# A change to a kernel

A Trainium2 kernel in Tile. Each change is traced through the code before it is run; then its result is given, and at the end why.

## The kernel

This version passes the check below. Lines that stand in the diff are not repeated here, as marked.

~~~python
import math
from contextlib import ExitStack
import concourse.bass as bass
import concourse.tile as tile
from concourse import mybir
from concourse.masks import make_identity
from concourse._compat import with_exitstack
F32 = mybir.dt.float32
BF16 = mybir.dt.bfloat16
I32 = mybir.dt.int32
AF = mybir.ActivationFunctionType
ALU = mybir.AluOpType
AX = mybir.AxisListType
PSUM = bass.MemoryType.PSUM
EPS = 1e-5
Q = 127.0
MAGIC = 12582912.0
RSQRT_SEED = float(0x5F3759DF)
@with_exitstack
def xattn_ffn_kernel(
    ctx: ExitStack,
    tc: tile.TileContext,
    x: bass.AP,
    cT: bass.AP,
    wq: bass.AP,
    wk: bass.AP,
    wv: bass.AP,
    wo: bass.AP,
    gq: bass.AP,
    gk: bass.AP,
    w1T: bass.AP,
    b1: bass.AP,
    w2T: bass.AP,
    b2: bass.AP,
    out: bass.AP,
):
    nc = tc.nc
    P = 128
    B, S, C = x.shape
    CC, SK = cT.shape[1:]
    INNER = wq.shape[1]
# ... lines 42 to 61 stand in the diff
    def mm_tile(name):
# ... lines 63 to 83 stand in the diff
        j = small.tile([P, 16], I32, tag="rs_j", name="rs_j")[:rows, :n]
        t = small.tile([P, 16], F32, tag="rs_t", name="rs_t")[:rows, :n]
        u = small.tile([P, 16], F32, tag="rs_u", name="rs_u")[:rows, :n]
        nc.vector.tensor_scalar(a, ss, scale, EPS, ALU.mult, ALU.add)
        nc.vector.tensor_single_scalar(i, a.bitcast(I32), 1, ALU.logical_shift_right)
        nc.vector.tensor_scalar(j, i, -1.0, RSQRT_SEED, ALU.mult, ALU.add)
        g = j.bitcast(F32)
        for _ in range(3):
            nc.vector.scalar_tensor_tensor(t, g, -0.5, g, ALU.mult, ALU.mult)
            nc.vector.tensor_tensor(u, t, a, ALU.mult)
            nc.vector.scalar_tensor_tensor(y, u, 1.5, g, ALU.add, ALU.mult)
            g = y
    def layernorm_stats(src, mv):
# ... lines 97 to 126 stand in the diff
            in_=srcT[i * n_k * P : (i + 1) * n_k * P, :].rearrange("(k p) n -> p k n", p=P),
        )
        return st
    def weight_absmax(srcT, width, i, pm, absmax, tag):
        st = weight_piece(srcT, width, i, f"{tag}_max")
        nc.vector.tensor_reduce(pm[:, i : i + 1], st, AX.X, ALU.max, apply_absolute_value=True)
        if i == NP - 1:
            pm1 = small.tile([P, 1], F32, tag="pm1", name=f"pm1_{tag}")
            nc.vector.tensor_reduce(pm1, pm, AX.X, ALU.max)
# ... lines 136 to 142 stand in the diff
        (w1T, F, absw1, w1q.rearrange("p k n -> p (k n)"), "w1"),
        (w2T, C, absw2, w2q.rearrange("p k n -> p (k n)"), "w2"),
    ):
        pm = const.tile([P, NP], F32, name=f"pm_{tag}")
        for i in range(NP):
# ... lines 148 to 454 stand in the diff
    from concourse.bass_utils import run_bass_kernel_spmd
    given = {
        "x": inputs["x"],
        "ctxT": np.asarray(inputs["ctx_1024"]).transpose(0, 2, 1),
        "wq": inputs["L0_xattn_Wq"],
        "wk": inputs["L0_xattn_Wk"],
        "wv": inputs["L0_xattn_Wv"],
        "wo": inputs["L0_xattn_Wo"],
        "gq": inputs["L0_xattn_gq"],
        "gk": inputs["L0_xattn_gk"],
        "w1T": np.asarray(inputs["L0_ffn_W1"]).T,
        "b1": inputs["L0_ffn_B1"],
        "w2T": np.asarray(inputs["L0_ffn_W2"]).T,
        "b2": inputs["L0_ffn_B2"],
    }
    nc = bacc.Bacc("TRN2", target_bir_lowering=False, num_devices=1)
    arrays, args = {}, []
    for name, a in given.items():
        a = np.ascontiguousarray(a)
        arrays[f"in_{name}"] = a
        args.append(nc.dram_tensor(f"in_{name}", a.shape, mybir.dt.from_np(a.dtype), kind="ExternalInput").ap())
    shape = np.shape(inputs["x"])
    args.append(nc.dram_tensor("out_0", shape, F32, kind="ExternalOutput").ap())
    with tile.TileContext(nc) as tc:
        xattn_ffn_kernel(tc, *args)
    r = run_bass_kernel_spmd(nc, [arrays], core_ids=[0])
    return r.results[0]["out_0"]
~~~

## The check

Each version is built for the chip and then run in the instruction-level simulator with its race detector on. The run must end, and the outputs must be finite and agree with the reference within bounds. A version can fail by a data race, a semaphore race, a deadlock, NaN or inf, wrong values, a read of memory that it has not written, or a refusal by the build. The simulator fills memory that was never written with NaN and refuses most reads of bytes that still belong to an earlier tile. Tile gives a tile its slot at its first write; tiles of one tag take their slots in the order in which the code first writes them, while other ready work may be reordered; a deadlock over slots is found when the kernel is built.

## Change 1, to the kernel above

~~~diff
--- before.py
+++ after.py
@@ -42,20 +42,22 @@
     D = gq.shape[0]
     F = w1T.shape[1]
     KC, KCC, KF = C // P, CC // P, F // P
-    HG = 2
+    HG = 4
     NG = INNER // (HG * D)
     GW = HG * D
     NJ = 3
     SJ = SK // NJ
-    T = B * S
-    TH = T // 2
-    BH = B // 2
     BP = 2
+    NPAIR = B // BP
+    TP = BP * S
     NW = 512
     PIECE = 2048
     NP = KC * F // PIECE
     const = ctx.enter_context(tc.tile_pool(name="const", bufs=1))
-    small = ctx.enter_context(tc.tile_pool(name="small", bufs=4))
+    small = ctx.enter_context(tc.tile_pool(name="small", bufs=3))
+    wpool = ctx.enter_context(tc.tile_pool(name="wpool", bufs=1))
+    work = ctx.enter_context(tc.tile_pool(name="work", bufs=2))
+    ffn = ctx.enter_context(tc.tile_pool(name="ffn", bufs=1))
     ps_mm = ctx.enter_context(tc.tile_pool(name="ps_mm", bufs=3, space=PSUM))
     ps_tr = ctx.enter_context(tc.tile_pool(name="ps_tr", bufs=2, space=PSUM))
     ps_sc = ctx.enter_context(tc.tile_pool(name="ps_sc", bufs=3, space=PSUM))
@@ -63,21 +65,24 @@
         return ps_mm.tile([P, NW], F32, tag="mm", name=name)
     def tr_tile(name):
         return ps_tr.tile([P, NW], F32, tag="tr", name=name)
+    def trh_tile(name):
+        return ps_tr.tile([P, 2 * NW], BF16, tag="tr", name=name)
     ident = const.tile([P, P], F32, name="ident")
     make_identity(nc, ident)
+    ident_h = const.tile([P, P], BF16, name="ident_h")
+    nc.vector.tensor_copy(ident_h, ident)
     ones = const.tile([P, 1], F32, name="ones")
     nc.vector.memset(ones, 1.0)
     neg_magic = const.tile([P, 1], F32, name="neg_magic")
     nc.vector.memset(neg_magic, -MAGIC)
-    cT_sb = const.tile([P, B, KCC, SK], F32, name="cT_sb")
-    c_sb = const.tile([SJ, B, NJ, CC], F32, name="c_sb")
-    aT = const.tile([P, KC, T], F32, name="aT")
     gq_sb = const.tile([D, 1], F32, name="gq_sb")
     gk_sb = const.tile([D, 1], F32, name="gk_sb")
     w1q = const.tile([P, KC, F], BF16, name="w1q")
     w2q = const.tile([P, KF, C], BF16, name="w2q")
     absw1 = const.tile([P, 1], F32, name="absw1")
     absw2 = const.tile([P, 1], F32, name="absw2")
+    b1_sb = const.tile([S, F], F32, name="b1_sb")
+    b2_sb = const.tile([S, C], F32, name="b2_sb")
     def rsqrt(y, ss, rows, n, scale):
         a = small.tile([P, 16], F32, tag="rs_a", name="rs_a")[:rows, :n]
         i = small.tile([P, 16], I32, tag="rs_i", name="rs_i")[:rows, :n]
@@ -97,30 +102,40 @@
         st = small.tile([S, 6], F32, tag="bn", name="bn")
         nc.vector.bn_stats(out=st, in_=src)
         nc.vector.bn_aggr(out=mv, in_=st)
-    def quantize(t, src, absmax, rows):
+    def quant_scale(absmax, rows):
         s = small.tile([P, 1], F32, tag="qs", name="qs")[:rows]
         nc.vector.reciprocal(s, absmax)
         nc.vector.tensor_scalar(s, s, Q, None, ALU.mult)
-        nc.vector.tensor_scalar(t, src, s, MAGIC, ALU.mult, ALU.add)
-        nc.vector.tensor_scalar(t, t, MAGIC + Q, MAGIC - Q, ALU.min, ALU.max)
-    attn_pools = ExitStack()
-    wpool = attn_pools.enter_context(tc.tile_pool(name="wpool", bufs=2))
-    work = attn_pools.enter_context(tc.tile_pool(name="work", bufs=2))
-    stage = attn_pools.enter_context(tc.tile_pool(name="stage", bufs=1))
-    xnT = work.tile([P, KC, T], F32, name="xnT", bufs=1)
-    def load_group(g):
-        cols = bass.ts(g, GW)
+        return s
+    def load_wq(g):
         wq_t = wpool.tile([P, KC, GW], F32, tag="wq", name=f"wq_{g}")
-        wk_t = wpool.tile([P, KCC, GW], F32, tag="wk", name=f"wk_{g}")
+        nc.sync.dma_start(
+            out=wq_t, in_=wq[:, bass.ts(g % NG, GW)].rearrange("(k p) n -> p k n", p=P)
+        )
+        return wq_t
+    def load_wk(g):
+        wk_t = wpool.tile([P, KCC, GW], F32, tag="wk", name=f"wk_{g}", bufs=2)
+        nc.sync.dma_start(
+            out=wk_t, in_=wk[:, bass.ts(g % NG, GW)].rearrange("(k p) n -> p k n", p=P)
+        )
+        return wk_t
+    def load_wvo(g):
+        cols = bass.ts(g % NG, GW)
         wv_t = wpool.tile([P, KCC, GW], F32, tag="wv", name=f"wv_{g}")
         wo_t = wpool.tile([P, HG, C], F32, tag="wo", name=f"wo_{g}")
-        nc.sync.dma_start(out=wq_t, in_=wq[:, cols].rearrange("(k p) n -> p k n", p=P))
-        nc.sync.dma_start(out=wk_t, in_=wk[:, cols].rearrange("(k p) n -> p k n", p=P))
         nc.sync.dma_start(out=wv_t, in_=wv[:, cols].rearrange("(k p) n -> p k n", p=P))
         nc.sync.dma_start(out=wo_t, in_=wo[cols, :].rearrange("(h p) c -> p h c", p=P))
-        return wq_t, wk_t, wv_t, wo_t
+        return wv_t, wo_t
+    def load_ctx(b):
+        t = work.tile([P, KCC, SK], F32, tag="cT", name=f"cT_{b}", bufs=3)
+        nc.sync.dma_start(out=t, in_=cT[b].rearrange("(k p) s -> p k s", p=P))
+        return t
+    def load_x(p):
+        t = work.tile([S, BP, C], F32, tag="x2", name=f"x2_{p}")
+        nc.sync.dma_start(out=t, in_=x[p * BP : (p + 1) * BP].rearrange("b s c -> s b c"))
+        return t
     def weight_piece(srcT, width, i, tag):
-        st = stage.tile([P, PIECE], F32, tag="stage", name=f"stage_{tag}_{i}")
+        st = ffn.tile([P, PIECE], F32, tag="hid", name=f"stage_{tag}_{i}")
         n_k = PIECE // width
         nc.sync.dma_start(
             out=st.rearrange("p (k n) -> p k n", n=width),
@@ -136,7 +151,8 @@
             nc.gpsimd.partition_all_reduce(absmax, pm1, P, bass.bass_isa.ReduceOp.max)
     def weight_quantize(srcT, width, i, absmax, dst, tag):
         st = weight_piece(srcT, width, i, f"{tag}_q")
-        quantize(st, st, absmax, P)
+        nc.vector.tensor_scalar(st, st, quant_scale(absmax, P), MAGIC, ALU.mult, ALU.add)
+        nc.vector.tensor_scalar(st, st, MAGIC + Q, MAGIC - Q, ALU.min, ALU.max)
         nc.scalar.activation(dst[:, bass.ts(i, PIECE)], st, AF.Identity, bias=neg_magic)
     weight_jobs = []
     for srcT, width, absmax, dst, tag in (
@@ -148,307 +164,342 @@
             weight_jobs.append(lambda a=(srcT, width, i, pm, absmax, tag): weight_absmax(*a))
         for i in range(NP):
             weight_jobs.append(lambda a=(srcT, width, i, absmax, dst, tag): weight_quantize(*a))
-    def first_layernorm(x_t, b0):
-        n = x_t.shape[1]
-        mv = small.tile([S, n, 2], F32, tag="mv", name=f"mv_{b0}")
-        for i in range(n):
+    def first_layernorm(p, x_t):
+        mv = small.tile([S, BP, 2], F32, tag="mv", name=f"mv_{p}")
+        for i in range(BP):
             layernorm_stats(x_t[:, i, :], mv[:, i, :])
-        rstd = small.tile([S, n], F32, tag="rstd", name=f"rstd_{b0}")
-        rsqrt(rstd, mv[:, :, 1], S, n, 1.0)
-        for i in range(n):
-            b = b0 + i
-            xi = x_t[:, i, :]
-            nc.vector.tensor_scalar(xi, xi, mv[:, i, 0:1], rstd[:, i : i + 1], ALU.subtract, ALU.mult)
-            pt = tr_tile(f"pxn_{b}")
+        rstd = small.tile([S, BP], F32, tag="rstd", name=f"rstd_{p}")
+        rsqrt(rstd, mv[:, :, 1], S, BP, 1.0)
+        xnT = work.tile([P, KC, TP], F32, tag="xnT", name=f"xnT_{p}")
+        for i in range(BP):
+            xn = ffn.tile([S, C], F32, tag="xn", name=f"xn_{p}_{i}")
+            nc.vector.tensor_scalar(
+                xn, x_t[:, i, :], mv[:, i, 0:1], rstd[:, i : i + 1], ALU.subtract, ALU.mult
+            )
+            pt = tr_tile(f"pxn_{p}_{i}")
             for k in range(KC):
-                nc.tensor.transpose(pt[:, k * S : (k + 1) * S], xi[:, k * P : (k + 1) * P], ident[:S, :S])
+                nc.tensor.transpose(pt[:, k * S : (k + 1) * S], xn[:, k * P : (k + 1) * P], ident[:S, :S])
             nc.scalar.copy(
-                xnT[:, :, b * S : (b + 1) * S], pt[:, : KC * S].rearrange("p (k s) -> p k s", s=S)
-            )
-    def context_rows(b):
+                xnT[:, :, i * S : (i + 1) * S], pt[:, : KC * S].rearrange("p (k s) -> p k s", s=S)
+            )
+        return xnT
+    def context_rows(b, cT_t):
+        c_t = work.tile([SJ, NJ, CC], F32, tag="c", name=f"c_{b}", bufs=3)
         for j0, j1 in ((0, 2), (2, 3)):
             pt = tr_tile(f"pc_{b}_{j0}")
             for j in range(j0, j1):
                 for k in range(KCC):
                     nc.tensor.transpose(
                         pt[:SJ, (j - j0) * CC + k * P : (j - j0) * CC + (k + 1) * P],
-                        cT_sb[:, b, k, j * SJ : (j + 1) * SJ], ident,
+                        cT_t[:, k, j * SJ : (j + 1) * SJ], ident,
                     )
             nc.scalar.copy(
-                c_sb[:, b, j0:j1, :].rearrange("p j c -> p (j c)"), pt[:SJ, : (j1 - j0) * CC]
-            )
-    def queries(g, half, wq_t):
-        qT = work.tile([D, HG, TH], F32, tag="qT", name=f"qT_{g}_{half}", bufs=3)
-        pss = ps_sc.tile([P, NW], F32, tag="sc", name=f"pss_{g}_{half}")
-        for h in range(HG):
-            pq = mm_tile(f"pq_{g}_{half}_{h}")
-            for k in range(KC):
-                nc.tensor.matmul(
-                    pq[:, :TH], wq_t[:, k, h * D : (h + 1) * D], xnT[:, k, bass.ts(half, TH)],
-                    start=(k == 0), stop=(k == KC - 1),
-                )
-            sq = work.tile([D, TH], F32, tag="qsq", name=f"qsq_{g}_{half}_{h}")
-            nc.scalar.activation(sq, pq[:, :TH], AF.Square)
-            nc.vector.tensor_scalar(qT[:, h, :], pq[:, :TH], gq_sb, None, ALU.mult)
-            for bb in range(BH):
-                col = bb * HG + h
-                nc.tensor.matmul(
-                    pss[:S, col : col + 1], sq[:, bb * S : (bb + 1) * S], ones, start=True, stop=True
-                )
-        rq = work.tile([S, BH * HG], F32, tag="rq", name=f"rq_{g}_{half}", bufs=3)
-        rsqrt(rq, pss[:S, : BH * HG], S, BH * HG, 1.0 / D)
+                c_t[:, j0:j1, :].rearrange("p j c -> p (j c)"), pt[:SJ, : (j1 - j0) * CC]
+            )
+        return c_t
+    def queries(G, wq_t, xnT):
+        qT = work.tile([D, HG, TP], F32, tag="qT", name=f"qT_{G}")
+        pss = ps_sc.tile([P, NW], F32, tag="sc", name=f"pss_{G}")
+        for h0 in range(0, HG, 2):
+            pq = mm_tile(f"pq_{G}_{h0}")
+            for h in range(h0, h0 + 2):
+                for k in range(KC):
+                    nc.tensor.matmul(
+                        pq[:, (h - h0) * TP : (h - h0 + 1) * TP], wq_t[:, k, h * D : (h + 1) * D],
+                        xnT[:, k, :], start=(k == 0), stop=(k == KC - 1),
+                    )
+            sq = work.tile([D, 2, TP], F32, tag="qsq", name=f"qsq_{G}_{h0}", bufs=1)
+            nc.scalar.activation(sq.rearrange("p h t -> p (h t)"), pq[:, : 2 * TP], AF.Square)
+            nc.vector.tensor_scalar(
+                qT[:, h0 : h0 + 2, :].rearrange("p h t -> p (h t)"), pq[:, : 2 * TP], gq_sb, None, ALU.mult
+            )
+            for h in range(h0, h0 + 2):
+                for i in range(BP):
+                    col = i * HG + h
+                    nc.tensor.matmul(
+                        pss[:S, col : col + 1], sq[:, h - h0, i * S : (i + 1) * S], ones,
+                        start=True, stop=True,
+                    )
+        rq = work.tile([S, BP * HG], F32, tag="rq", name=f"rq_{G}")
+        rsqrt(rq, pss[:S, : BP * HG], S, BP * HG, 1.0 / D)
         nc.vector.tensor_scalar(rq, rq, 1.0 / math.sqrt(D), None, ALU.mult)
         return qT, rq
-    def keys(g, b, wk_t):
-        kk = work.tile([SJ, NJ, GW], F32, tag="kk", name=f"kk_{g}_{b}", bufs=3)
-        for j0, j1 in ((0, 2), (2, 3)):
-            pk = mm_tile(f"pkk_{g}_{b}_{j0}")
-            for j in range(j0, j1):
-                for k in range(KCC):
-                    nc.tensor.matmul(
-                        pk[:SJ, (j - j0) * GW : (j - j0 + 1) * GW],
-                        cT_sb[:, b, k, j * SJ : (j + 1) * SJ], wk_t[:, k, :],
-                        start=(k == 0), stop=(k == KCC - 1),
-                    )
-            nc.scalar.copy(kk[:, j0:j1, :].rearrange("p j n -> p (j n)"), pk[:SJ, : (j1 - j0) * GW])
-        sq = work.tile([SJ, NJ, GW], F32, tag="ksq", name=f"ksq_{g}_{b}", bufs=1)
-        nc.gpsimd.tensor_tensor(sq, kk, kk, ALU.mult)
-        ss = small.tile([SJ, NJ * HG], F32, tag="kss", name=f"kss_{g}_{b}")
-        nc.vector.tensor_reduce(ss, sq.rearrange("p j (h d) -> p (j h) d", d=D), AX.X, ALU.add)
-        rk = small.tile([SJ, NJ * HG], F32, tag="rk", name=f"rk_{g}_{b}")
-        rsqrt(rk, ss, SJ, NJ * HG, 1.0 / D)
-        kv = kk.rearrange("p j (h d) -> p (j h) d", d=D)
-        nc.vector.tensor_tensor(kv, kv, rk.unsqueeze(2).to_broadcast([SJ, NJ * HG, D]), ALU.mult)
+    def keys(u, cT_t, wk_t):
+        kk = work.tile([SJ, NJ, GW], F32, tag="kk", name=f"kk_{u}")
+        ss = small.tile([SJ, NJ, HG], F32, tag="kss", name=f"kss_{u}")
+        for j in range(NJ):
+            pk = mm_tile(f"pkk_{u}_{j}")
+            for k in range(KCC):
+                nc.tensor.matmul(
+                    pk[:SJ, :GW], cT_t[:, k, j * SJ : (j + 1) * SJ], wk_t[:, k, :],
+                    start=(k == 0), stop=(k == KCC - 1),
+                )
+            nc.scalar.copy(kk[:, j, :], pk[:SJ, :GW])
+            sq = work.tile([SJ, GW], F32, tag="ksq", name=f"ksq_{u}_{j}")
+            nc.gpsimd.tensor_tensor(sq, kk[:, j, :], kk[:, j, :], ALU.mult)
+            nc.vector.tensor_reduce(ss[:, j, :], sq.rearrange("p (h d) -> p h d", d=D), AX.X, ALU.add)
+        rk = small.tile([SJ, NJ, HG], F32, tag="rk", name=f"rk_{u}")
+        rsqrt(rk.rearrange("p j h -> p (j h)"), ss.rearrange("p j h -> p (j h)"), SJ, NJ * HG, 1.0 / D)
+        for j in range(NJ):
+            kv = kk[:, j, :].rearrange("p (h d) -> p h d", d=D)
+            nc.vector.tensor_tensor(kv, kv, rk[:, j, :].unsqueeze(2).to_broadcast([SJ, HG, D]), ALU.mult)
         return kk
-    def keys_T(g, b, kk):
-        kT = work.tile([D, HG, SK], F32, tag="kT", name=f"kT_{g}_{b}")
+    def keys_T(u, kk):
+        kT = work.tile([D, HG, SK], F32, tag="kT", name=f"kT_{u}")
         for h in range(HG):
-            pk = tr_tile(f"pk_{g}_{b}_{h}")
+            pk = tr_tile(f"pk_{u}_{h}")
             for j in range(NJ):
                 nc.tensor.transpose(
                     pk[:, j * SJ : (j + 1) * SJ], kk[:, j, h * D : (h + 1) * D], ident[:SJ, :SJ]
                 )
-            nc.scalar.activation(kT[:, h, :], pk[:, :SK], AF.Copy, scale=gk_sb)
+            if h % 2:
+                nc.vector.tensor_scalar(kT[:, h, :], pk[:, :SK], gk_sb, None, ALU.mult)
+            else:
+                nc.scalar.activation(kT[:, h, :], pk[:, :SK], AF.Copy, scale=gk_sb)
         return kT
-    def attention_probs(g, b, qT, rq, kT):
+    def attention_probs(u, qT, rq, kT):
         probs = []
-        bb = b % BH
+        i = u % BP
         for h in range(HG):
-            sc = ps_sc.tile([P, NW], F32, tag="sc", name=f"sc_{g}_{b}_{h}")
+            sc = ps_sc.tile([P, NW], F32, tag="sc", name=f"sc_{u}_{h}")
             nc.tensor.matmul(
-                sc[:S, :SK], qT[:, h, bb * S : (bb + 1) * S], kT[:, h, :], start=True, stop=True
-            )
-            scale = rq[:, bb * HG + h : bb * HG + h + 1]
-            top = small.tile([S, 1], F32, tag="top", name=f"top_{g}_{b}_{h}")
+                sc[:S, :SK], qT[:, h, i * S : (i + 1) * S], kT[:, h, :], start=True, stop=True
+            )
+            scale = rq[:, i * HG + h : i * HG + h + 1]
+            top = small.tile([S, 1], F32, tag="top", name=f"top_{u}_{h}", bufs=4)
             nc.vector.tensor_reduce(top, sc[:S, :SK], AX.X, ALU.max, negate=True)
-            bias = small.tile([S, 1], F32, tag="bias", name=f"bias_{g}_{b}_{h}")
+            bias = small.tile([S, 1], F32, tag="bias", name=f"bias_{u}_{h}", bufs=4)
             nc.vector.tensor_tensor(bias, top, scale, ALU.mult)
-            p = work.tile([S, SK], F32, tag="p", name=f"p_{g}_{b}_{h}", bufs=3)
-            total = small.tile([S, 1], F32, tag="total", name=f"total_{g}_{b}_{h}")
+            p = work.tile([S, SK], F32, tag="p", name=f"p_{u}_{h}", bufs=5)
+            total = small.tile([S, 1], F32, tag="total", name=f"total_{u}_{h}", bufs=4)
             nc.scalar.activation(p, sc[:S, :SK], AF.Exp, bias=bias, scale=scale, accum_out=total)
-            inv = small.tile([S, 1], F32, tag="inv", name=f"inv_{g}_{b}_{h}")
+            inv = small.tile([S, 1], F32, tag="inv", name=f"inv_{u}_{h}", bufs=4)
             nc.vector.reciprocal(inv, total)
             nc.vector.tensor_scalar(p, p, inv, None, ALU.mult)
             probs.append(p)
         return probs
-    def probs_T(g, b, probs):
-        pT = work.tile([SJ, NJ, HG, S], F32, tag="pT", name=f"pT_{g}_{b}")
+    def probs_T(u, probs):
+        pT = work.tile([SJ, NJ, HG, S], F32, tag="pT", name=f"pT_{u}")
         for h in range(HG):
-            pp = tr_tile(f"pp_{g}_{b}_{h}")
+            pp = tr_tile(f"pp_{u}_{h}")
             for j in range(NJ):
                 nc.tensor.transpose(
                     pp[:SJ, j * S : (j + 1) * S], probs[h][:, j * SJ : (j + 1) * SJ], ident[:S, :S]
                 )
             src = pp[:SJ, : NJ * S].rearrange("p (j s) -> p j s", s=S)
             if h % 2:
+                nc.vector.tensor_copy(pT[:, :, h, :], src)
+            else:
                 nc.scalar.copy(pT[:, :, h, :], src)
-            else:
-                nc.vector.tensor_copy(pT[:, :, h, :], src)
         return pT
     weighed = {}
-    def weigh_context(g, b, pT):
-        pair = b // BP
-        if b % BP == 0:
-            weighed[g, pair] = work.tile(
-                [P, KCC, HG, BP, S], F32, tag="wc", name=f"wc_{g}_{pair}", bufs=3
-            )
-        pu = mm_tile(f"pu_{g}_{b}")
+    def weigh_context(u, c_t, pT):
+        G, i = divmod(u, BP)
+        if i == 0:
+            weighed[G] = work.tile([P, KCC, HG, BP, S], F32, tag="wc", name=f"wc_{G}", bufs=1)
         for k in range(KCC):
+            pu = mm_tile(f"pu_{u}_{k}")
             for j in range(NJ):
                 nc.tensor.matmul(
-                    pu[:, k * HG * S : (k + 1) * HG * S], c_sb[:, b, j, k * P : (k + 1) * P],
+                    pu[:, : HG * S], c_t[:, j, k * P : (k + 1) * P],
                     pT[:, j, :, :].rearrange("p h s -> p (h s)"),
                     start=(j == 0), stop=(j == NJ - 1),
                 )
-        nc.scalar.copy(
-            weighed[g, pair][:, :, :, b % BP, :].rearrange("p k h s -> p (k h) s"),
-            pu[:, : KCC * HG * S].rearrange("p (n s) -> p n s", s=S),
-        )
-    def values(g, half, wv_t):
-        oT = work.tile([D, HG, TH], F32, tag="oT", name=f"oT_{g}_{half}")
-        pairs = [weighed.pop((g, q)) for q in range(half * BH // BP, (half + 1) * BH // BP)]
-        for h in range(HG):
-            po = mm_tile(f"po_{g}_{half}_{h}")
-            for i, wc in enumerate(pairs):
+            nc.scalar.copy(
+                weighed[G][:, k, :, i, :], pu[:, : HG * S].rearrange("p (h s) -> p h s", s=S)
+            )
+    def values(G, wv_t):
+        oT = work.tile([D, HG, TP], F32, tag="oT", name=f"oT_{G}", bufs=1)
+        wc = weighed.pop(G)
+        for h0 in range(0, HG, 2):
+            po = mm_tile(f"po_{G}_{h0}")
+            for h in range(h0, h0 + 2):
                 for k in range(KCC):
                     nc.tensor.matmul(
-                        po[:, i * BP * S : (i + 1) * BP * S], wv_t[:, k, h * D : (h + 1) * D],
+                        po[:, (h - h0) * TP : (h - h0 + 1) * TP], wv_t[:, k, h * D : (h + 1) * D],
                         wc[:, k, h, :, :].rearrange("p b s -> p (b s)"),
                         start=(k == 0), stop=(k == KCC - 1),
                     )
-            nc.scalar.copy(oT[:, h, :], po[:, :TH])
+            nc.scalar.copy(oT[:, h0 : h0 + 2, :].rearrange("p h t -> p (h t)"), po[:, : 2 * TP])
         return oT
-    def project_out(g, half, oT, wo_t):
-        for c in range(KC):
-            pw = mm_tile(f"pw_{g}_{half}_{c}")
-            for h in range(HG):
-                nc.tensor.matmul(
-                    pw[:, :TH], wo_t[:, h, c * P : (c + 1) * P], oT[:, h, :],
-                    start=(h == 0), stop=(h == HG - 1),
-                )
-            dst = aT[:, c, bass.ts(half, TH)]
+    aTs = {}
+    def project_out(G, oT, wo_t):
+        p, g = divmod(G, NG)
+        if g == 0:
+            aTs[p] = work.tile([P, KC, TP], F32, tag="aT", name=f"aT_{p}", bufs=1)
+        for c0 in range(0, KC, 2):
+            pw = mm_tile(f"pw_{G}_{c0}")
+            for c in range(c0, c0 + 2):
+                for h in range(HG):
+                    nc.tensor.matmul(
+                        pw[:, (c - c0) * TP : (c - c0 + 1) * TP], wo_t[:, h, c * P : (c + 1) * P],
+                        oT[:, h, :], start=(h == 0), stop=(h == HG - 1),
+                    )
+            dst = aTs[p][:, c0 : c0 + 2, :].rearrange("p c t -> p (c t)")
             if g == 0:
-                nc.vector.tensor_copy(dst, pw[:, :TH])
+                nc.vector.tensor_copy(dst, pw[:, : 2 * TP])
             else:
-                nc.vector.tensor_tensor(dst, dst, pw[:, :TH], ALU.add)
-    def load_x(half):
-        st = stage.tile([P, PIECE], F32, tag="stage", name=f"stage_x_{half}")
-        x_t = st[:S, :].rearrange("s (b c) -> s b c", c=C)
-        for b in range(0, BH, 2):
-            b0 = half * BH + b
-            nc.sync.dma_start(out=x_t[:, b : b + 2, :], in_=x[b0 : b0 + 2].rearrange("b s c -> s b c"))
-        return x_t
-    def load_ctx(b):
-        nc.sync.dma_start(out=cT_sb[:, b, :, :], in_=cT[b].rearrange("(k p) s -> p k s", p=P))
-    x_t = load_x(0)
-    groups = {0: load_group(0)}
-    nc.sync.dma_start(out=gq_sb, in_=gq.rearrange("(d o) -> d o", o=1))
-    nc.sync.dma_start(out=gk_sb, in_=gk.rearrange("(d o) -> d o", o=1))
-    for b in range(3):
-        load_ctx(b)
-    for b in range(0, BH, 2):
-        first_layernorm(x_t[:, b : b + 2, :], b)
-    x_t = load_x(1)
-    for b in range(3, B):
-        load_ctx(b)
-    queried = {}
-    NU = NG * B
-    kks, kTs, pTs = {}, {}, {}
-    def make_k(u):
-        if u < NU:
-            g, b = divmod(u, B)
-            kks[u] = keys(g, b, groups[g][1])
-    def make_kT(u):
-        if u < NU:
-            kTs[u] = keys_T(*divmod(u, B), kks.pop(u))
-    make_k(0)
-    queried[0, 0] = queries(0, 0, groups[0][0])
-    make_kT(0)
-    make_k(1)
-    context_rows(0)
-    for u in range(NU + 1):
-        g, b = divmod(u, B)
-        done = None
-        if u < NU:
-            if b == 0 and g + 1 < NG:
-                groups[g + 1] = load_group(g + 1)
-            probs = attention_probs(g, b, *queried[g, b // BH], kTs.pop(u))
-        if u > 0:
-            gd, bd = divmod(u - 1, B)
-            weigh_context(gd, bd, pTs.pop(u - 1))
-            if bd % BH == BH - 1:
-                done = gd, bd // BH
-        make_k(u + 2)
-        if done is not None:
-            oT = values(*done, groups[done[0]][2])
-        if u < NU:
-            pTs[u] = probs_T(g, b, probs)
-        if done is not None:
-            project_out(*done, oT, groups[done[0]][3])
-        if u == 0:
-            for i in range(0, BH, 2):
-                first_layernorm(x_t[:, i : i + 2, :], BH + i)
-        if u + 1 < B:
-            context_rows(u + 1)
-        if u == 1:
-            queried[0, 1] = queries(0, 1, groups[0][0])
-        if g + 1 < NG and b in (2, 5):
-            half = (2, 5).index(b)
-            queried[g + 1, half] = queries(g + 1, half, groups[g + 1][0])
-        make_kT(u + 1)
-        if u >= B and weight_jobs and u % 2 == 0:
-            weight_jobs.pop(0)()
-    attn_pools.close()
-    ffn = ctx.enter_context(tc.tile_pool(name="ffn", bufs=2))
-    b1_sb = ffn.tile([S, F], F32, name="b1_sb", bufs=1)
-    b2_sb = ffn.tile([S, C], F32, name="b2_sb", bufs=1)
-    nc.sync.dma_start(out=b1_sb, in_=b1.partition_broadcast(S))
-    nc.sync.dma_start(out=b2_sb, in_=b2.partition_broadcast(S))
-    x2 = ffn.tile([S, B, C], F32, name="x2", bufs=1)
-    for b in range(0, B, 2):
-        nc.sync.dma_start(out=x2[:, b : b + 2, :], in_=x[b : b + 2].rearrange("b s c -> s b c"))
+                nc.vector.tensor_tensor(dst, dst, pw[:, : 2 * TP], ALU.add)
     def row_absmax(src, name):
         m = small.tile([S, 1], F32, tag="rowmax", name=name)
         nc.vector.tensor_reduce(m, src, AX.X, ALU.max, apply_absolute_value=True)
         return m
     def dequant_scale(m, absw, name):
-        d = small.tile([S, 1], F32, tag="deq", name=name)
+        d = small.tile([S, 1], F32, tag="deq", name=name, bufs=4)
         nc.vector.tensor_scalar(d, m, absw[:S], 1.0 / (Q * Q), ALU.mult, ALU.mult)
         return d
-    def quantized_T(t, n, tag, name):
-        dst = ffn.tile([P, n, S], BF16, tag=tag, name=name)
-        for k0 in range(0, n, 4):
-            pt = tr_tile(f"{name}_{k0}")
-            for k in range(4):
+    def quantize_rows(dst, t, absmax):
+        nc.vector.tensor_scalar(t, t, quant_scale(absmax, S), MAGIC, ALU.mult, ALU.add)
+        nc.vector.tensor_scalar(dst, t, MAGIC, Q, ALU.subtract, ALU.min)
+    def transpose_rows(dst, src, n, name):
+        step = min(n, 8)
+        for k0 in range(0, n, step):
+            pt = trh_tile(f"{name}_{k0}")
+            for k in range(step):
                 nc.tensor.transpose(
-                    pt[:, k * S : (k + 1) * S], t[:, (k0 + k) * P : (k0 + k + 1) * P], ident[:S, :S]
+                    pt[:, k * S : (k + 1) * S], src[:, (k0 + k) * P : (k0 + k + 1) * P], ident_h[:S, :S]
                 )
-            nc.scalar.activation(
-                dst[:, k0 : k0 + 4, :].rearrange("p k s -> p (k s)"), pt[:, : 4 * S],
-                AF.Identity, bias=neg_magic,
-            )
-        return dst
-    def ffn_in(b):
-        pa = ps_sc.tile([P, NW], F32, tag="sc", name=f"pa_{b}")
-        for c in range(KC):
-            nc.tensor.transpose(pa[:S, c * P : (c + 1) * P], aT[:, c, b * S : (b + 1) * S], ident)
-        nc.vector.tensor_tensor(x2[:, b, :], x2[:, b, :], pa[:S, :C], ALU.add)
-        mv = small.tile([S, 2], F32, tag="mv2", name=f"mv2_{b}")
-        layernorm_stats(x2[:, b, :], mv)
-        rstd = small.tile([S, 1], F32, tag="rstd2", name=f"rstd2_{b}")
-        rsqrt(rstd, mv[:, 1:2], S, 1, 1.0)
-        xn = ffn.tile([S, C], F32, tag="xn2", name=f"xn2_{b}")
-        nc.vector.tensor_scalar(xn, x2[:, b, :], mv[:, 0:1], rstd, ALU.subtract, ALU.mult)
-        m = row_absmax(xn, f"m1_{b}")
-        quantize(xn, xn, m, S)
-        return quantized_T(xn, KC, "xqT", f"xqT_{b}"), dequant_scale(m, absw1, f"d1_{b}")
-    def ffn_rest(b, xqT, d1):
-        hid = ffn.tile([S, F], F32, tag="hid", name=f"hid_{b}")
-        for n in range(F // NW):
-            cols = bass.ts(n, NW)
-            ph = mm_tile(f"ph_{b}_{n}")
-            for k in range(KC):
-                nc.tensor.matmul(ph[:S, :], xqT[:, k, :], w1q[:, k, cols], start=(k == 0), stop=(k == KC - 1))
-            pre = ffn.tile([S, NW], F32, tag="pre", name=f"pre_{b}_{n}", bufs=3)
-            nc.vector.scalar_tensor_tensor(pre, ph[:S, :], d1, b1_sb[:, cols], ALU.mult, ALU.add)
-            nc.scalar.activation(hid[:, cols], pre, AF.Gelu_apprx_tanh)
-        m = row_absmax(hid, f"m2_{b}")
-        quantize(hid, hid, m, S)
-        hqT = quantized_T(hid, KF, "hqT", f"hqT_{b}")
-        d2 = dequant_scale(m, absw2, f"d2_{b}")
-        py = ps_sc.tile([P, NW], F32, tag="sc", name=f"py_{b}")
-        for k in range(KF):
-            nc.tensor.matmul(py[:S, :C], hqT[:, k, :], w2q[:, k, :], start=(k == 0), stop=(k == KF - 1))
-        y = ffn.tile([S, C], F32, tag="y", name=f"y_{b}")
-        nc.vector.scalar_tensor_tensor(y, py[:S, :C], d2, b2_sb, ALU.mult, ALU.add)
-        nc.gpsimd.tensor_tensor(y, y, x2[:, b, :], ALU.add)
-        nc.sync.dma_start(out=out[b], in_=y)
-    nxt = ffn_in(0)
-    for b in range(B):
-        cur = nxt
-        if b + 1 < B:
-            nxt = ffn_in(b + 1)
-        ffn_rest(b, *cur)
+            nc.vector.tensor_copy(
+                dst[:, k0 : k0 + step, :].rearrange("p k s -> p (k s)"), pt[:, : step * S]
+            )
+    def ffn_steps(p, x2):
+        mv = small.tile([S, BP, 2], F32, tag="mv2", name=f"mv2_{p}", bufs=2)
+        rstd = small.tile([S, BP], F32, tag="rstd2", name=f"rstd2_{p}", bufs=2)
+        st = {}
+        def residual():
+            for i in range(BP):
+                pa = tr_tile(f"pa_{p}_{i}")
+                for c in range(KC):
+                    nc.tensor.transpose(
+                        pa[:S, c * P : (c + 1) * P], aTs[p][:, c, i * S : (i + 1) * S], ident
+                    )
+                nc.vector.tensor_tensor(x2[:, i, :], x2[:, i, :], pa[:S, :C], ALU.add)
+                layernorm_stats(x2[:, i, :], mv[:, i, :])
+            rsqrt(rstd, mv[:, :, 1], S, BP, 1.0)
+        def first(i):
+            xn = ffn.tile([S, C], F32, tag="xn", name=f"xn2_{p}_{i}")
+            nc.vector.tensor_scalar(
+                xn, x2[:, i, :], mv[:, i, 0:1], rstd[:, i : i + 1], ALU.subtract, ALU.mult
+            )
+            m = row_absmax(xn, f"m1_{p}_{i}")
+            d1 = dequant_scale(m, absw1, f"d1_{p}_{i}")
+            xq = ffn.tile([S, C], BF16, tag="xq", name=f"xq_{p}_{i}")
+            quantize_rows(xq, xn, m)
+            xqT = ffn.tile([P, KC, S], BF16, tag="xqT", name=f"xqT_{p}_{i}")
+            transpose_rows(xqT, xq, KC, f"pxq_{p}_{i}")
+            hid = ffn.tile([P, PIECE], F32, tag="hid", name=f"hid_{p}_{i}")[:S, :]
+            for n in range(F // NW):
+                cols = bass.ts(n, NW)
+                ph = mm_tile(f"ph_{p}_{i}_{n}")
+                for k in range(KC):
+                    nc.tensor.matmul(
+                        ph[:S, :], xqT[:, k, :], w1q[:, k, cols], start=(k == 0), stop=(k == KC - 1)
+                    )
+                nc.vector.scalar_tensor_tensor(
+                    hid[:, cols], ph[:S, :], d1, b1_sb[:, cols], ALU.mult, ALU.add
+                )
+            nc.scalar.activation(hid, hid, AF.Gelu_apprx_tanh)
+            st["hid"] = hid
+        def middle(i):
+            hid = st.pop("hid")
+            m = row_absmax(hid, f"m2_{p}_{i}")
+            st["d2"] = dequant_scale(m, absw2, f"d2_{p}_{i}")
+            hq = ffn.tile([S, F], BF16, tag="hq", name=f"hq_{p}_{i}")
+            quantize_rows(hq, hid, m)
+            st["hq"] = hq
+        def last(i):
+            hqT = ffn.tile([P, KF, S], BF16, tag="hqT", name=f"hqT_{p}_{i}")
+            transpose_rows(hqT, st.pop("hq"), KF, f"phq_{p}_{i}")
+            py = mm_tile(f"py_{p}_{i}")
+            for k in range(KF):
+                nc.tensor.matmul(py[:S, :C], hqT[:, k, :], w2q[:, k, :], start=(k == 0), stop=(k == KF - 1))
+            y = ffn.tile([S, C], F32, tag="y", name=f"y_{p}_{i}")
+            nc.vector.scalar_tensor_tensor(y, py[:S, :C], st.pop("d2"), b2_sb, ALU.mult, ALU.add)
+            nc.gpsimd.tensor_tensor(y, y, x2[:, i, :], ALU.add)
+            nc.sync.dma_start(out=out[p * BP + i], in_=y)
+        steps = [residual]
+        for i in range(BP):
+            steps += [lambda i=i: first(i), lambda i=i: middle(i), lambda i=i: last(i)]
+        return steps
+    NGG = NPAIR * NG
+    NU = NGG * BP
+    cTs, cs, kks, kTs, pTs, queried = {}, {}, {}, {}, {}, {}
+    wqs, wks, wvos, xs, xnTs = {}, {}, {}, {}, {}
+    def batch_of(u):
+        return u // (NG * BP) * BP + u % BP
+    def make_k(u):
+        if u < NU:
+            kks[u] = keys(u, cTs[batch_of(u)], wks[u // BP])
+    def make_kT(u):
+        if u < NU:
+            kTs[u] = keys_T(u, kks.pop(u))
+    xs[0] = load_x(0)
+    wqs[0] = load_wq(0)
+    wks[0] = load_wk(0)
+    cTs[0] = load_ctx(0)
+    nc.sync.dma_start(out=gq_sb, in_=gq.rearrange("(d o) -> d o", o=1))
+    nc.sync.dma_start(out=gk_sb, in_=gk.rearrange("(d o) -> d o", o=1))
+    cTs[1] = load_ctx(1)
+    wks[1] = load_wk(1)
+    wvos[0] = load_wvo(0)
+    xnTs[0] = first_layernorm(0, xs[0])
+    queried[0] = queries(0, wqs.pop(0), xnTs[0])
+    wqs[1] = load_wq(1)
+    make_k(0)
+    make_kT(0)
+    make_k(1)
+    cs[0] = context_rows(0, cTs[0])
+    cs[1] = context_rows(1, cTs[1])
+    nc.sync.dma_start(out=b1_sb, in_=b1.partition_broadcast(S))
+    nc.sync.dma_start(out=b2_sb, in_=b2.partition_broadcast(S))
+    steps = []
+    for u in range(NU + 1):
+        G, i = divmod(u, BP)
+        p, g = divmod(G, NG)
+        ends = i == 0 and u > 0
+        if u < NU:
+            probs = attention_probs(u, *queried[G], kTs.pop(u))
+        if u > 0:
+            weigh_context(u - 1, cs[batch_of(u - 1)], pTs.pop(u - 1))
+        if i == BP - 1 and G + 1 < NGG:
+            queried[G + 1] = queries(G + 1, wqs.pop(G + 1), xnTs[(G + 1) // NG])
+            if G + 2 < NGG:
+                wqs[G + 2] = load_wq(G + 2)
+        make_k(u + 2)
+        if i == BP - 1 and G + 2 < NGG:
+            wks[G + 2] = load_wk(G + 2)
+        if ends:
+            oT = values(G - 1, wvos[G - 1][0])
+        if u < NU:
+            pTs[u] = probs_T(u, probs)
+        if ends:
+            project_out(G - 1, oT, wvos.pop(G - 1)[1])
+            if G < NGG:
+                wvos[G] = load_wvo(G)
+            if G % NG == 0:
+                steps = ffn_steps(G // NG - 1, xs[G // NG - 1])
+        elif steps:
+            steps.pop(0)()
+        if u < NU and p + 1 < NPAIR:
+            if (g, i) == (1, 0):
+                xs[p + 1] = load_x(p + 1)
+                cTs[(p + 1) * BP] = load_ctx((p + 1) * BP)
+            if (g, i) == (2, 0):
+                xnTs[p + 1] = first_layernorm(p + 1, xs[p + 1])
+            if (g, i) == (2, 1):
+                cs[(p + 1) * BP] = context_rows((p + 1) * BP, cTs[(p + 1) * BP])
+            if (g, i) == (3, 0):
+                cTs[(p + 1) * BP + 1] = load_ctx((p + 1) * BP + 1)
+        if u < NU and p > 0 and (g, i) == (0, 1):
+            cs[p * BP + 1] = context_rows(p * BP + 1, cTs[p * BP + 1])
+        if ends and steps and g > 0:
+            steps.pop(0)()
+        make_kT(u + 1)
+        for _ in range(2 if u > 0 else 0):
+            if weight_jobs and u < NG * BP + 2:
+                weight_jobs.pop(0)()
+    for step in steps:
+        step()
 def kernel(**inputs):
     import numpy as np
     import concourse.bacc as bacc
~~~

### Trace

1. Hunks in order.
- Constants: `HG` 2→4, `GW = HG*D`, `TP = BP*S`; `small` bufs 3; `wpool` (1), `work` (2), `ffn` (1) now live for the whole kernel.
- New `trh_tile` (BF16 PSUM, tag `tr`), `ident_h`; `cT_sb`, `c_sb`, `aT` leave `const`; `b1_sb`, `b2_sb` enter.
- Loads split per tag `wq`, `wk`, `wv`, `wo`, `cT`, `x2`; weight staging shares tag `hid`.
- `weight_quantize` inlines the quantisation.
- Attention is reorganised per batch pair, and the FFN steps are interleaved in the unit loop.

2. Shapes. The input shapes are not printed. The old code gives B=8 (`b in (2, 5)`), C=512 (stage 2048 = BH·C), D=128, F=2048, NP=4, `2*CC ≤ 512` and `TH = 4S ≤ 512`. So GW=512 and `HG*S`, `2*TP` ≤ 512 fit a bank. `trh_tile` is 1024 bf16 = 2 KiB, and `step*S` ≤ 1024. The schedule uses g=1,2,3, which presumes NG=4 (INNER=2048); INNER is not printed. With NG=4: NGG=16, NU=32.

3. SBUF per partition, assuming S=128, CC=256, SK=384.
- const: w1q 16, w2q 16, b1 8, b2 2, identities 0.75; about 43 KiB.
- wpool: wq 8, wk 2×4, wv 4, wo 8; 28 KiB.
- work: cT 9, x2 8, xnT 8, c 9, qT 8, qsq 2, kk 12, ksq 4, kT 12, p 7.5, pT 12, wc 8, oT 4, aT 4; about 108 KiB.
- ffn: hid 8, xn 2, xq 1, xqT 1, hq 4, hqT 4, y 2; 22 KiB.
- The total is about 201 KiB plus roughly 2.5 KiB of `small`. The Trainium skill (SBUF — State Buffer) gives about 208 KiB usable. These are upper values for S, SK and CC, each capped by the bank limits, so a byte sum cannot be formed more exactly; the bound of about 203.5 KiB stays under.

4. Do the dictionary keys exist in time? `queried[G+1]` is made at i=1 of G and read at u=2(G+1). `wks[G+2]` loads after `make_k(u+2)` at i=1, and the next trip's `make_k` needs `wks[G+2]`: present. At u=6, `make_k(8)` needs `cTs[2]`, loaded at u=2. At u=7, `make_k(9)` needs `cTs[3]`, loaded at u=6. At u=7, `queries(4)` needs `xnTs[1]`, made at u=4. `cs[2]` (u=5) is read at u=9; `cs[3]` (u=9, end) at u=10. `wvos[G]` loads at u=2G and is used at u=2G+2. No key is missing.

5. Context slots, 3 each. `cT_3` (u=6) needs the slot of `cT_0`, whose last reader is `make_k(6)` at u=4. `cT_4` (u=10) replaces `cT_1` (last read u=5). `c_3` (u=9) replaces `c_0`, last read by `weigh_context(6)` at u=7. `c_4` (u=13) replaces `c_1` (u=8). Every reader precedes the new write.

6. `wk` (2 slots): `wk_2` loads at u=1 into the slot of `wk_0`, read by `make_k(0)`, `make_k(1)` in the prologue. `wq`, `wv`, `wo` (1 slot) load directly after `queries` and `project_out` respectively.

7. `kk` (2): `kk_{u+1}` is live and `kk_{u+2}` is written at trip u; `kk_u` was consumed by `make_kT` one trip before. `kT`, `pT`, `qT`, `rq` have two live at most. `p`: 4 per trip against 5 slots, read by `probs_T` in the same trip. `wc` (1): `wc_G` is first written at u=2G+1; `values(G-1)` read its predecessor at u=2G. PSUM `sc`: each score tile is released by its own Exp, and `pss` by its `rsqrt`.

8. FFN step timing for pair 0. At u=8 the list is created and g=0, so nothing pops. u=9 runs `residual`; u=10 `first(0)` (ends, g=1); u=11 `middle(0)`; u=12 `last(0)`; u=13 to 15 the same for i=1. All 7 finish before the list is replaced at u=16. `aT_1` (1 slot) is first written at u=10, after `residual` read `aT_0` at u=9. For pair 3, u=32 creates the steps and the trailing loop runs them.

9. Tag `hid` and weight jobs. There are 4·NP = 16 jobs, two per trip for u=1..8, so all are written before `first(0)` at u=10 reads `absw1`, `w1q`. `hid_0_0` then takes a free slot, `middle` consumes it, and the next `first` follows. Tag `xn`: `first(0)` at u=10 and `first_layernorm` at u=12 each consume their tile inside the call.

10. Tag `x2`, 2 slots: can the third load deadlock? `x2_0` loads in the prologue, `x2_1` at u=2, and `x2_2` at u=10 (p=1, g=1, i=0). `x2_0` is still read by `last(1)` at u=15: `y, y, x2[:, i, :]`. So `x2_2` waits for the slot until the u=15 code runs. `first_layernorm(2)` at u=12 reads `x2_2`.

11. Does the u=15 code depend on that layernorm? At u=12 the order is `first_layernorm(2, …)` and then `steps.pop` (`last(0)`). The layernorm writes `xn_2_0`, `xn_2_1` on tag `xn` of pool `ffn`, which has one slot, through `tensor_scalar(xn, x_t[:, i, :], …)`; this needs `x2_2`. At u=13, `first(1)` writes `xn2_0_1`, also `tag="xn"`. Tiles of one tag are first written in code order, so `xn2_0_1` must follow `xn_2_1`.

12. The chain: `x2_2` needs a slot. `x2_1` is held until pair 1's FFN (u=17..23), which needs later same-tag tiles, so only `x2_0` could free one. `x2_0` is released after `last(1)`, which needs `hq` from `middle(1)`, then `hid` from `first(1)`, then `xn2_0_1`, which follows `xn_2_0`, which reads `x2_2`. `first(1)` itself also reads `x2_0`. The cycle is closed. Tag `tr` binds it a second time: `pxn_2_*` precede `pxq_0_1`, and the `rs_*` tiles add further ordering. `load_x` passes no `bufs`, so the pool's 2 applies and no third slot breaks it.

13. Remaining places. The BF16 transposes write even, aligned runs, the form the Trainium skill (PSUM — Partial Sum Buffer) gives as landing correctly, and integers up to 127 are exact in bf16. `quantize_rows` drops the lower clamp, but values scaled by the row absmax stay at or above −127. The two groups in one bank (`pq`, `po`, `pw`) run in sequence, so the second `start` clears bits only after the first group ends. GpSimd operands (`kk`, `y`, `x2`) are in SBUF.

14. Weighing. The slot cycle of steps 10 to 12 holds on every schedule, given NG=4 and B=8, and a slot deadlock is reported at build. Space is near the limit but bounded under it; an overflow is the only rival and is less likely. The forecast is a deadlock found while the kernel is built.

Verdict before the run: it deadlocks (chance of passing: 5 in 100).

### Result

The version deadlocked.

~~~text
DeadlockException: Deadlock detected!
Tile x2_2_2579 (needed by I-2580, InstDMACopy from kernel.py::135) is waiting for a slot of tag 'x2' of pool 'work' (bufs=2); all of that tag's slots are held by x2_0_100, x2_1_851.
Tile wq_8_3238 (needed by I-3239, InstDMACopy from kernel.py::112) is waiting for a slot of tag 'wq' of pool 'wpool' (bufs=1); all of that tag's slots are held by wq_7_2761.
Tile wk_9_3735 (needed by I-3736, InstDMACopy from kernel.py::118) is waiting for a slot of tag 'wk' of pool 'wpool' (bufs=2); all of that tag's slots are held by wk_7_2807, wk_8_3284.
Tile cT_6_4415 (needed by I-4416, InstDMACopy from kernel.py::131) is waiting for a slot of tag 'cT' of pool 'work' (bufs=3); all of that tag's slots are held by cT_3_1721, cT_4_2581, cT_5_3544.
Tile wv_7_3540 (needed by I-3542, InstDMACopy from kernel.py::126) is waiting for a slot of tag 'wv' of pool 'wpool' (bufs=1); all of that tag's slots are held by wv_6_3017.
Tile wo_7_3541 (needed by I-3543, InstDMACopy from kernel.py::127) is waiting for a slot of tag 'wo' of pool 'wpool' (bufs=1); all of that tag's slots are held by wo_6_3018.
If the tiles on a line above must be live at the same time, raise bufs= for their tag or give some of them another tag.
  line 529, in kernel: with tile.TileContext(nc) as tc:
~~~

## Trying a fix

Steps 10 to 12 found this fault: `x2_2` (I-2580) lacks a slot because bufs=2 is held by `x2_0` and `x2_1`. The `wq`, `wk`, `cT`, `wv` and `wo` lines follow from that stall. `load_x` must supply a third slot; moving code would reshape the interleaving.

~~~diff
--- before.py
+++ after.py
@@ -132,5 +132,5 @@
         return t
     def load_x(p):
-        t = work.tile([S, BP, C], F32, tag="x2", name=f"x2_{p}")
+        t = work.tile([S, BP, C], F32, tag="x2", name=f"x2_{p}", bufs=3)
         nc.sync.dma_start(out=t, in_=x[p * BP : (p + 1) * BP].rearrange("b s c -> s b c"))
         return t
~~~

`x2_2` takes the third slot at u=10; `x2_3`, at u=18, follows the last read of `x2_0` at u=15. The slot adds 4 KiB, about 207.5 KiB at step 3's maxima. At those maxima the passing kernel would already need over 209 KiB, so the real shapes are likely smaller. The other tags recount cleanly; wrong values or a hidden race remain the smaller risk. Chance of passing: 87 in 100.

The patched version passed the check.

The run confirms that a third `x2` slot lets the build order every instruction, that the result agrees with the reference, and that the added 4 KiB fits. It does not confirm the estimated totals of about 207.5 and 209 KiB; the patched version was not run on a chip. The patch cures the fault for the check. It gives up that space, and the prefetch and interleaved steps stay. The try's "must" is too strong: a reload of x for the residual add under a tag of its own, in the manner of the old code, would also break this cycle.

## Why change 1 failed

Tiles of one tag are first written in code order. A load may wait for a slot while other ready work runs, but the work that releases the slot must not be ordered behind that load or a reader of its tile. Here one link is the one-slot tag `xn`, and tag `tr` is another, so a separate tag for `xn2` alone would not break the cycle; the message does not print these links, the code does. Before the change the FFN reloaded x into its own `x2` after attention, so no staged tile was held for the residual add.

On a chip. The build stops while the instructions are being ordered, so no program exists and nothing reaches a chip.

The trace in hindsight. Steps 10 to 12 decided it, by the real cause. Steps 2 to 12 rested on unprinted shapes and a presumed NG=4; the message, with `wq_8` and `wk_9` waiting beside `x2_2`, agrees with that. Step 3's doubt about space is settled as far as the check goes: the patched version holds one more `x2` tile and still builds. Step 3 is wrong that a bank limit caps SK at 384: a bank would take 512 columns, and 384 comes from `SJ = SK // NJ`, which must fit 128 partitions.

To carry over. When a prefetched tile is held across software-pipelined stages, list for its tag the trip of each load and of each tile's last reader. Where a load must wait for a slot, check whether the releasing reader is ordered, through data or any shared tag, behind the load or a consumer of the new tile.
